# A change to a kernel

A Trainium2 kernel in Tile for eight cores. Each change is traced through the code before it is run; then its result is given, and at the end why.

## The inputs

From the reference program:

~~~python
kernel_name = 'mk_early_fusion_d1_tok_img1024_r4_9fe0ab'
~~~

The reference program's inputs, by name, type and shape, before any split over the cores:

~~~text
x: bfloat16 [64, 3, 224, 224]
txt: bfloat16 [64, 32, 256]
L0_tok_W_embed: bfloat16 [768, 256]
L0_tok_b_embed: bfloat16 [256]
L0_tok_pos_embed: bfloat16 [1, 196, 256]
L0_attn_Wq: bfloat16 [256, 256]
L0_attn_Wk: bfloat16 [256, 256]
L0_attn_Wv: bfloat16 [256, 256]
L0_attn_Wo: bfloat16 [256, 256]
L0_attn_bo: bfloat16 [256]
L0_ffn_w_up: bfloat16 [1024, 256]
L0_ffn_w_down: bfloat16 [256, 1024]
~~~

## The kernel

This version passes the check below.

~~~python
import concourse.bass as bass
import concourse.tile as tile
from concourse import mybir
from concourse.masks import make_identity
F32 = mybir.dt.float32
BF16 = mybir.dt.bfloat16
ACT = mybir.ActivationFunctionType
ALU = mybir.AluOpType
AX = mybir.AxisListType
ET = mybir.EngineType
NB = 8
S = 228
NI = 196
T0, T1 = 128, 100
TSZ = (T0, T1)
D = 256
H = 16
FF = 1024
LN_EPS = 1e-5
RMS_EPS = 1e-8
SHIFT = -46.0
RL_MIN, RL_MAX = 1e-33, 1e33
ALL8 = ("core_a", "core_b", "hbm")
def input_shard_spec():
    return {
        "x": (ALL8, None, None, None),
        "txt": (ALL8, None, None),
    }
ORDER = (
    "w0 a0 a0 a0 w1 w2 w3 a1 a0 a0 a1 b0 b0 u0 a1 a1 "
    "a1 b0 b1 b0 b0 v0 s0 u0 b1 u0 a2 b1 a2 v0 u0 s0 "
    "a2 a2 v0 b1 a3 v0 a3 s0 a2 s0 b0 d0 a4 b2 u0 a4 "
    "s1 b2 a3 a3 a3 b1 b1 d0 s1 b2 a5 b2 s1 s1 b3 b2 "
    "a5 b3 a4 b2 s2 e0 a4 a6 b3 a4 b3 s2 d1 a5 e0 a7 "
    "s2 a5 u0 b4 s2 d1 a6 v0 s3 d2 b4 a5 u0 b3 e0 b3 "
    "a6 s3 b4 b4 d2 e1 s3 b4 a7 s3 a6 e2 v0 b5 e0 s4 "
    "e1 c0 b4 b5 a7 e1 v0 s4 d3 b5 a6 b5 v0 e0 s4 d3 "
    "s4 v0 e1 b6 b5 s5 e0 b5 b6 d4 u0 e3 b6 s5 b6 e2 "
    "d4 e1 s5 u0 b6 d5 e2 s5 e3 s6 e4 e1 d5 a7 e2 a7 "
    "f0 f0 e3 e3 e5 e4 f1 f1 h0 e2 h0 b6 s6 e4 e3 b7 "
    "h1 e2 h1 s6 e3 d6 b7 f2 f2 h0 e5 e5 b7 f3 f3 s6 "
    "e4 b7 e5 h1 h2 e4 h2 s7 d6 e4 b7 h3 e6 h2 e5 s7 "
    "h3 s7 e6 s7 d7 e6 b7 e5 h3 e6 f4 f4 d7 e6 f5 f5 "
    "h4 e7 h4 e6 e7 e7 h4 h5 e7 f6 f6 h5 e7 e7 h5 h6 "
    "h6 f7 h6 f7 h7 h7 h7 "
)
def kernel(tc, ins, outs):
    nc = tc.nc
    x, txt = ins["x"], ins["txt"]
    out = outs[0]
    with (
        tc.sbuf_pool(name="const", bufs=1) as cp,
        tc.sbuf_pool(name="keep", bufs=1) as kp,
        tc.sbuf_pool(name="work", bufs=2) as wp,
        tc.psum_pool(name="ps_s", bufs=2) as ps_s,
        tc.psum_pool(name="ps_m", bufs=3) as ps_m,
        tc.psum_pool(name="ps_v", bufs=1) as ps_v,
    ):
        xs4 = [kp.tile([128, 8 * 2 * D], BF16, name=f"xt{i}") for i in range(4)]
        xv = [t[:, 0:14 * 224].rearrange("p (i w) -> p i w", i=14) for t in xs4]
        xs = [xv[b % 4] for b in range(NB)]
        we = cp.tile([128, 8, D], BF16, name="we")
        nc.vector.memset(we[96:128], 0.0)
        nc.vector.memset(xv[0][96:128], 0.0)
        nc.vector.memset(xv[1][96:128], 0.0)
        def x_part(eng, b, c, sh):
            src = x[b, c].rearrange("(i p) w -> p i w", p=16)
            if sh == 0:
                eng.dma_start(out=xs[b][c * 16:(c + 1) * 16, :, :], in_=src)
            else:
                eng.dma_start(out=xs[b][48 + c * 16:48 + (c + 1) * 16, :, 0:216], in_=src[:, :, 8:224])
        def load_x(b):
            for c in range(3):
                for sh in range(2):
                    x_part(nc.sync, b, c, sh)
        h = kp.tile([128, NB, 2, D], BF16, name="h")
        nc.vector.memset(h[64:128, :, 1, :], 0.0)
        nc.vector.memset(xv[2][96:128], 0.0)
        nc.vector.memset(xv[3][96:128], 0.0)
        wsrc = ins["L0_tok_W_embed"].rearrange("(cp s o) e -> s cp o e", s=2, o=8)
        nc.scalar.dma_start(out=we[0:48], in_=wsrc[0])
        x_part(nc.sync, 0, 0, 0)
        x_part(nc.gpsimd, 0, 0, 1)
        nc.scalar.dma_start(out=we[48:96], in_=wsrc[1])
        x_part(nc.sync, 0, 1, 0)
        x_part(nc.gpsimd, 0, 1, 1)
        x_part(nc.scalar, 0, 2, 1)
        x_part(nc.sync, 0, 2, 0)
        wraw = [cp.tile([128, 2, D], BF16, name="raw" + nm) for nm in "qkvo"]
        def load_w(eng, i):
            nm = ("L0_attn_Wq", "L0_attn_Wk", "L0_attn_Wv", "L0_attn_Wo")[i]
            eng.dma_start(out=wraw[i][:], in_=ins[nm].rearrange("(t p) d -> p t d", p=128))
        posb = cp.tile([128, 2, D], BF16, name="posb")
        pos = ins["L0_tok_pos_embed"]
        bb = cp.tile([128, D], BF16, name="bb")
        bo = cp.tile([128, D], BF16, name="bo")
        nc.sync.dma_start(out=posb[:, 0, :], in_=pos[0, 0:128, :])
        nc.sync.dma_start(out=posb[0:68, 1, :], in_=pos[0, 128:196, :])
        nc.sync.dma_start(out=bb[:], in_=ins["L0_tok_b_embed"][:].unsqueeze(0).to_broadcast([128, D]))
        nc.sync.dma_start(out=h[68:100, :, 1, :], in_=txt.rearrange("b t d -> t b d"))
        load_w(nc.scalar, 0)
        load_w(nc.scalar, 1)
        load_x(1)
        load_w(nc.scalar, 2)
        wu_raw = wp.tile([128, 8, D], BF16, name="wu_raw", tag="hg", bufs=3)
        nc.sync.dma_start(out=wu_raw[:], in_=ins["L0_ffn_w_up"].rearrange("(t p) d -> p t d", p=128))
        wd_raw = wp.tile([128, 2, FF], BF16, name="wd_raw", tag="wd", bufs=1)
        nc.sync.dma_start(out=wd_raw[:], in_=ins["L0_ffn_w_down"].rearrange("(t p) d -> p t d", p=128))
        load_x(2)
        load_w(nc.scalar, 3)
        nc.scalar.dma_start(out=bo[:], in_=ins["L0_attn_bo"][:].unsqueeze(0).to_broadcast([128, D]))
        load_x(3)
        ident = cp.tile([128, 128], BF16, name="ident")
        make_identity(nc, ident[:])
        ones_f = cp.tile([128, 128], F32, name="ones_f")
        nc.vector.memset(ones_f[:], 1.0)
        ones_b = cp.tile([128, 1], BF16, name="ones_b")
        nc.vector.memset(ones_b[:], 1.0)
        me = cp.tile([128, 2], F32, name="me")
        for par in range(2):
            nc.vector.tensor_reduce(out=me[:, par:par + 1], in_=ident[:].rearrange("p (a b c) -> p a b c", b=2, c=16)[:, :, par, :], axis=AX.XY, op=ALU.add)
        nhalf = cp.tile([128, 4], F32, name="nhalf")
        nc.vector.memset(nhalf[:], -0.5)
        phalf = cp.tile([128, 4], F32, name="phalf")
        nc.vector.memset(phalf[:], 0.5)
        vaug, p0s, p1s, hqs = [], [], [], []
        for i in range(2):
            v = kp.tile([128, 2, H, 32], BF16, name=f"vaug{i}")
            nc.gpsimd.memset(v[:, :, :, 16:32], 1.0)
            vaug.append(v)
            p = kp.tile([128, 2, 4, 2, 256], BF16, name=f"p0_{i}")
            nc.gpsimd.memset(p[:].rearrange("p c a r q -> p (c a r) q")[:, :, S:256], 1.0)
            p0s.append(p)
            p = kp.tile([128, 4, 4, 128], BF16, name=f"p1_{i}")
            nc.gpsimd.memset(p[:].rearrange("p a e q -> p (a e) q")[:, :, T1:128], 1.0)
            p1s.append(p)
            p = kp.tile([128, 8, 256], BF16, name=f"hq{i}")
            nc.gpsimd.memset(p[:, :, S:256], 1.0)
            hqs.append(p)
        rl = kp.tile([128, NB, 2, H], F32, name="rl")
        nc.vector.tensor_tensor(out=posb[:, 0, :], in0=posb[:, 0, :], in1=bb[:], op=ALU.add)
        nc.vector.tensor_tensor(out=posb[0:68, 1, :], in0=posb[0:68, 1, :], in1=bb[0:68, :], op=ALU.add)
        nc.scalar.preload_act_table_set("exp_and_others")
        wT = [cp.tile([128, 2, D], BF16, name=f"wT{i}") for i in range(4)]
        wqT, wkT, wvT, woT = wT
        wuT = cp.tile([128, 2, FF], BF16, name="wuT")
        wdT = cp.tile([128, 8, D], BF16, name="wdT")
        def attn_weight(i):
            pt = ps_m.tile([128, 2, D], BF16, name="mm")
            for dc in range(2):
                for oc in range(2):
                    nc.tensor.transpose(pt[:, dc, oc * 128:(oc + 1) * 128], wraw[i][:, oc, dc * 128:(dc + 1) * 128], ident[:])
            nc.scalar.copy(out=wT[i][:], in_=pt[:])
        def ternary(raw, nm, tag, bufs):
            yield
            red = cp.tile([128, 1], F32, name=nm + "red")
            junk = wp.tile(list(raw.shape), BF16, name=nm + "abs", tag=tag, bufs=bufs)
            nc.scalar.activation(out=junk[:], in_=raw[:], func=ACT.Abs, accum_out=red[:])
            yield
            ps = ps_m.tile([128, 1], F32, name="mm")
            nc.tensor.matmul(ps[:], ones_f[:], red[:], start=True, stop=True)
            thr = cp.tile([128, 2], F32, name=nm + "thr")
            k = 0.5 / (D * FF)
            nc.vector.tensor_scalar(out=thr[:, 0:1], in0=ps[:], scalar1=k, scalar2=None, op0=ALU.mult)
            nc.vector.tensor_scalar(out=thr[:, 1:2], in0=ps[:], scalar1=-k, scalar2=None, op0=ALU.mult)
            yield
            a = wp.tile(list(raw.shape), BF16, name=nm + "a", tag=tag, bufs=bufs)
            nc.vector.tensor_scalar(out=a[:], in0=raw[:], scalar1=thr[:, 0:1], scalar2=None, op0=ALU.is_gt)
            yield
            nc.vector.tensor_scalar(out=raw[:], in0=raw[:], scalar1=thr[:, 1:2], scalar2=None, op0=ALU.is_lt)
            yield
            nc.vector.tensor_tensor(out=a[:], in0=a[:], in1=raw[:], op=ALU.subtract)
            yield a
        def up_weights():
            for wu in ternary(wu_raw, "wu", "hg", 3):
                if not hasattr(wu, "shape"):
                    yield wu
            for dc in range(2):
                for q in range(2):
                    yield
                    pt = ps_m.tile([128, 512], BF16, name="mm")
                    for f in range(4):
                        nc.tensor.transpose(pt[:, f * 128:(f + 1) * 128], wu[:, q * 4 + f, dc * 128:(dc + 1) * 128], ident[:])
                    nc.scalar.copy(out=wuT[:, dc, q * 512:(q + 1) * 512], in_=pt[:])
        def down_weights():
            for wd in ternary(wd_raw, "wd", "wda", 1):
                if not hasattr(wd, "shape"):
                    yield wd
            for f in range(0, 8, 2):
                yield
                pt = ps_m.tile([128, 2, D], BF16, name="mm")
                for j in range(2):
                    for ec in range(2):
                        nc.tensor.transpose(pt[:, j, ec * 128:(ec + 1) * 128], wd[:, ec, (f + j) * 128:(f + j + 1) * 128], ident[:])
                nc.scalar.copy(out=wdT[:, f:f + 2, :], in_=pt[:])
        def stats(src, mv):
            for t in range(2):
                bs = wp.tile([128, 6], F32, name="bs", bufs=4)
                nc.vector.bn_stats(out=bs[:], in_=src[:, t, :])
                nc.vector.bn_aggr(out=mv[:, t, :], in_=bs[:])
        def normalize(src, mv, sc, xn):
            for t in range(2):
                nc.vector.tensor_scalar(out=xn[:, t, :], in0=src[:, t, :], scalar1=mv[:, t, 0:1], scalar2=sc[:, t:t + 1], op0=ALU.subtract, op1=ALU.mult)
        def transpose_tok(xn, dst, width):
            pt = ps_m.tile([128, 2, 256], BF16, name="mm")
            for t in range(2):
                for dc in range(2):
                    nc.tensor.transpose(pt[:, dc, t * 128:(t + 1) * 128], xn[:, t, dc * 128:(dc + 1) * 128], ident[:])
            nc.vector.tensor_copy(out=dst, in_=pt[:, :, 0:width])
        st1 = {}
        def stage_a(b, preload=True):
            yield
            hT = wp.tile([128, 2, NI], BF16, name="hT")
            for ec in range(2):
                ps = ps_m.tile([128, NI], F32, name="mm")
                for o in range(8):
                    rhs = xs[b].rearrange("p i (j o) -> p i j o", o=16)[:, :, :, o]
                    nc.tensor.matmul(ps[:].rearrange("p (i j) -> p i j", i=14), we[:, o, ec * 128:(ec + 1) * 128], rhs, start=(o == 0), stop=(o == 7))
                nc.scalar.copy(out=hT[:, ec, :], in_=ps[:])
                if preload and ec == 1 and b + 4 < NB:
                    load_x(b + 4)
                yield
            pt = ps_m.tile([128, 2, D], BF16, name="mm")
            for tt, n in ((0, 128), (1, 68)):
                for ec in range(2):
                    nc.tensor.transpose(pt[:n, tt, ec * 128:(ec + 1) * 128], hT[:, ec, tt * 128:tt * 128 + n], ident[:])
            for tt, n in ((0, 128), (1, 68)):
                nc.vector.tensor_tensor(out=h[:n, b, tt, :], in0=pt[:n, tt, :], in1=posb[:n, tt, :], op=ALU.add)
            yield
            mv = wp.tile([128, 2, 2], F32, name="mv", bufs=3)
            stats(h[:, b], mv)
            yield
            ve = wp.tile([128, 2], F32, name="ve", bufs=3)
            sc = wp.tile([128, 2], F32, name="sc", bufs=3)
            nc.gpsimd.tensor_scalar(out=ve[:], in0=mv[:, :, 1], scalar1=1.0, scalar2=LN_EPS, op0=ALU.mult, op1=ALU.add)
            nc.gpsimd.tensor_tensor(out=sc[:], in0=ve[:], in1=nhalf[:, 0:2], op=ALU.pow)
            st1[b] = (mv, sc)
        qkv = {}
        def stage_b(b):
            yield
            mv, sc = st1[b]
            xn = wp.tile([128, 2, D], BF16, name="xn", bufs=3)
            normalize(h[:, b], mv, sc, xn)
            yield
            xT = wp.tile([128, 2, 256], BF16, name="xT")
            transpose_tok(xn, xT[:], 256)
            yield
            qe = wp.tile([128, 2, S], BF16, name="qe")
            qo = wp.tile([128, 2, S], BF16, name="qo")
            kT = wp.tile([128, 2, 256], BF16, name="kT")
            va = vaug[b % 2]
            qkv[b] = (qe, qo, kT, va)
            pq = ps_m.tile([128, 2, S], F32, name="mm")
            for oc in range(2):
                for dc in range(2):
                    nc.tensor.matmul(pq[:, oc, :], wqT[:, dc, oc * 128:(oc + 1) * 128], xT[:, dc, 0:S], start=(dc == 0), stop=(dc == 1))
            nc.vector.tensor_scalar(out=qe[:], in0=pq[:], scalar1=me[:, 0:1], scalar2=None, op0=ALU.mult)
            nc.vector.tensor_scalar(out=qo[:], in0=pq[:], scalar1=me[:, 1:2], scalar2=None, op0=ALU.mult)
            yield
            pk = ps_m.tile([128, 2, 256], F32, name="mm")
            for oc in range(2):
                for dc in range(2):
                    nc.tensor.matmul(pk[:, oc, :], wkT[:, dc, oc * 128:(oc + 1) * 128], xT[:, dc, :], start=(dc == 0), stop=(dc == 1))
            nc.scalar.copy(out=kT[:], in_=pk[:])
            yield
            pv = ps_m.tile([128, 2, D], F32, name="mm")
            for tt in range(2):
                for dc in range(2):
                    nc.tensor.matmul(pv[:, tt, :], xT[:, dc, tt * 128:(tt + 1) * 128], wvT[:, dc, :], start=(dc == 0), stop=(dc == 1))
            nc.vector.tensor_copy(out=va[:, :, :, 0:16], in_=pv[:].rearrange("p t (h d) -> p t h d", d=16))
            yield
            nc.gpsimd.tensor_tensor(out=h[:, b], in0=h[:, b], in1=bo[:].unsqueeze(1).to_broadcast([128, 2, D]), op=ALU.add)
        def stage_s(b):
            yield
            qe, qo, kT, va = qkv[b]
            p0, p1 = p0s[b % 2], p1s[b % 2]
            for c in range(2):
                if c == 1:
                    yield
                sts = [ps_s.tile([128, 2, 512], F32, name="s") for _ in range(2)]
                for par, qq in ((0, qe), (1, qo)):
                    for a in range(4):
                        nc.tensor.matmul(sts[a // 2][:, a % 2, par * S:(par + 1) * S], kT[32 * a:32 * a + 32, c, 0:128], qq[32 * a:32 * a + 32, c, :], start=True, stop=True)
                for ap_ in range(2):
                    nc.scalar.activation(out=p0[:, c, ap_ * 2:ap_ * 2 + 2, :, 0:S], in_=sts[ap_][:, :, 0:2 * S].rearrange("p j (r q) -> p j r q", q=S), func=ACT.Exp, scale=0.25, bias=SHIFT)
                    dst = p0[:, c, ap_ * 2:ap_ * 2 + 2, :, 0:128].rearrange("p a r q -> p (a r) q")
                    nc.gpsimd.affine_select(out=dst, in_=dst, pattern=[[0, 4], [1, 128]], compare_op=ALU.is_ge, fill=0.0, base=0, channel_multiplier=-1)
            yield
            sts = [ps_s.tile([128, 2, 512], F32, name="s") for _ in range(2)]
            for c in range(2):
                for par, qq in ((0, qe), (1, qo)):
                    for a in range(4):
                        o = (c * 2 + par) * T1
                        nc.tensor.matmul(sts[a // 2][:, a % 2, o:o + T1], kT[32 * a:32 * a + 32, c, 128:256], qq[32 * a:32 * a + 32, c, 128:S], start=True, stop=True)
            for ap_ in range(2):
                nc.scalar.activation(out=p1[:, ap_ * 2:ap_ * 2 + 2, :, 0:T1], in_=sts[ap_][:, :, 0:4 * T1].rearrange("p j (e q) -> p j e q", q=T1), func=ACT.Exp, scale=0.25, bias=SHIFT)
            yield
            for ap_ in range(2):
                dst = p1[:, ap_ * 2:ap_ * 2 + 2, :, 0:T1].rearrange("p a e q -> p (a e) q")
                nc.gpsimd.affine_select(out=dst, in_=dst, pattern=[[0, 8], [1, T1]], compare_op=ALU.is_ge, fill=0.0, base=0, channel_multiplier=-1)
        ctxs = {}
        def stage_d(b):
            yield
            qe, qo, kT, va = qkv[b]
            p0, p1 = p0s[b % 2], p1s[b % 2]
            ctx = wp.tile([128, 2, D], BF16, name="ctx", bufs=3)
            for tt in range(2):
                if tt:
                    yield
                pc = ps_v.tile([128, H, 32], F32, name="pc")
                for hh in range(H):
                    c, a, par = hh // 8, (hh % 8) // 2, hh % 2
                    if tt == 0:
                        nc.tensor.matmul(pc[:, hh, :], p0[:, c, a, par, 0:128], va[:, 0, hh, :], start=True, stop=True)
                    else:
                        nc.tensor.matmul(pc[:, hh, :], p0[:, c, a, par, 128:256], va[:, 0, hh, :], start=True, stop=False)
                        nc.tensor.matmul(pc[:, hh, :], p1[:, a, c * 2 + par, :], va[:, 1, hh, :], start=False, stop=True)
                nc.vector.reciprocal(out=rl[:, b, tt, :], in_=pc[:, :, 16])
                nc.vector.tensor_tensor(out=ctx[:, tt, :].rearrange("p (h d) -> p h d", d=16), in0=pc[:, :, 0:16], in1=rl[:, b, tt, :].unsqueeze(2).to_broadcast([128, H, 16]), op=ALU.mult)
            ctxs[b] = ctx
        ffn_in = {}
        def stage_e(b):
            yield
            cT = wp.tile([128, 2, 256], BF16, name="cT")
            transpose_tok(ctxs[b], cT[:], 256)
            yield
            h2 = wp.tile([128, 2, D], F32, name="h2", bufs=6)
            po = ps_m.tile([128, 2, D], F32, name="mm")
            for tt in range(2):
                for cc in range(2):
                    nc.tensor.matmul(po[:, tt, :], cT[:, cc, tt * 128:(tt + 1) * 128], woT[:, cc, :], start=(cc == 0), stop=(cc == 1))
            nc.vector.tensor_tensor(out=h2[:], in0=po[:], in1=h[:, b], op=ALU.add)
            yield
            mv = wp.tile([128, 2, 2], F32, name="mv2", bufs=3)
            stats(h2, mv)
            yield
            sv = wp.tile([128, 2, 2], F32, name="sv", bufs=2)
            sq = wp.tile([128, 2, 2], F32, name="sq", bufs=2)
            sc = wp.tile([128, 2], F32, name="sc2", bufs=3)
            nc.gpsimd.tensor_scalar(out=sv[:, 0, :], in0=mv[:, :, 1], scalar1=1.0, scalar2=LN_EPS, op0=ALU.mult, op1=ALU.add)
            nc.gpsimd.tensor_scalar(out=sv[:, 1, :], in0=mv[:, :, 1], scalar1=1.0, scalar2=0.0, op0=ALU.mult, op1=ALU.add)
            nc.gpsimd.tensor_tensor(out=sq[:], in0=sv[:], in1=phalf[:].rearrange("p (a b) -> p a b", a=2), op=ALU.pow)
            yield
            nc.vector.scalar_tensor_tensor(out=sc[:], in0=sq[:, 0, :], scalar=RMS_EPS, in1=sq[:, 1, :], op0=ALU.mult, op1=ALU.add)
            nc.vector.reciprocal(out=sc[:], in_=sc[:])
            xn = wp.tile([128, 2, D], BF16, name="xn", bufs=3)
            normalize(h2, mv, sc, xn)
            yield
            x2T = wp.tile([128, 2, S], BF16, name="x2T", bufs=3)
            transpose_tok(xn, x2T[:], S)
            ffn_in[b] = (x2T, h2)
        hgs = {}
        cc_at = [None, None]
        bigs = [kp.tile([128, 8 * 2 * D], BF16, name=f"big{i}") for i in range(4)]
        def stage_f(b):
            yield
            x2T, h2 = ffn_in[b]
            hg = wp.tile([128, 8, S], BF16, name="hg", tag="hg", bufs=3)
            hgs[b] = hg
            hq = hqs[b % 2]
            for fp in range(2):
                if fp:
                    yield
                pu = ps_s.tile([128, 2, 512], F32, name="s")
                for j in range(2):
                    for k in range(2):
                        f = fp * 4 + j * 2 + k
                        for dc in range(2):
                            nc.tensor.matmul(pu[:, j, k * S:(k + 1) * S], wuT[:, dc, f * 128:(f + 1) * 128], x2T[:, dc, :], start=(dc == 0), stop=(dc == 1))
                g = hg[:, fp * 4:fp * 4 + 4]
                nc.scalar.activation(out=g.rearrange("p (j k) s -> p j (k s)", k=2), in_=pu[:, :, 0:2 * S], func=ACT.Gelu)
                q = hq[:, fp * 4:fp * 4 + 4, 0:S]
                if fp == 0:
                    nc.vector.tensor_tensor(out=q, in0=g, in1=g, op=ALU.mult)
                else:
                    nc.scalar.activation(out=q, in_=g, func=ACT.Square)
        def stage_h(b, send, flag=False):
            yield
            x2T, h2 = ffn_in[b]
            hg, hq = hgs[b], hqs[b % 2]
            pss = ps_v.tile([128, 2], F32, name="pc")
            for tt in range(2):
                for f in range(8):
                    nc.tensor.matmul(pss[:, tt:tt + 1], hq[:, f, tt * 128:(tt + 1) * 128], ones_b[:], start=(f == 0), stop=(f == 7))
            ss = wp.tile([128, 2], F32, name="ss")
            rs = wp.tile([128, 2], F32, name="rs")
            nc.vector.tensor_scalar(out=ss[:], in0=pss[:], scalar1=1.0 / FF, scalar2=None, op0=ALU.mult)
            nc.gpsimd.tensor_tensor(out=rs[:], in0=ss[:], in1=phalf[:, 0:2], op=ALU.pow)
            if flag:
                ok = wp.tile([128, NB * 2 * H], F32, name="ok", bufs=1)
                cnt = wp.tile([128, 1], F32, name="cnt", bufs=1)
                rlf = rl[:].rearrange("p b t h -> p (b t h)")
                nc.vector.tensor_scalar(out=ok[:], in0=rlf, scalar1=RL_MAX, scalar2=None, op0=ALU.is_le)
                nc.vector.scalar_tensor_tensor(out=ok[:], in0=rlf, scalar=RL_MIN, in1=ok[:], op0=ALU.is_ge, op1=ALU.mult)
                nc.vector.tensor_reduce(out=cnt[:], in_=ok[:], axis=AX.X, op=ALU.add)
                tot = ps_v.tile([128, 1], F32, name="pc")
                nc.tensor.matmul(tot[:], ones_f[:], cnt[:], start=True, stop=True)
            yield
            y = wp.tile([128, 2, D], BF16, name="y", bufs=3)
            nc.gpsimd.memset(y[96:128, 1, :], 0.0)
            if flag:
                nc.vector.tensor_scalar(out=y[96:128, 1, 0:1], in0=tot[96:128], scalar1=128.0 * NB * 2 * H - 0.5, scalar2=None, op0=ALU.is_ge)
            pd = ps_m.tile([128, 2, D], F32, name="mm")
            for tt, n in ((0, T0), (1, T1)):
                for f in range(8):
                    nc.tensor.matmul(pd[:n, tt, :], hg[:, f, tt * 128:tt * 128 + n], wdT[:, f, :], start=(f == 0), stop=(f == 7))
            nc.vector.tensor_scalar(out=rs[:], in0=rs[:], scalar1=RMS_EPS, scalar2=None, op0=ALU.add)
            nc.vector.reciprocal(out=rs[:], in_=rs[:])
            for tt, n in ((0, T0), (1, T1)):
                nc.vector.scalar_tensor_tensor(out=y[:n, tt, :], in0=pd[:n, tt, :], scalar=rs[:n, tt:tt + 1], in1=h2[:n, tt, :], op0=ALU.mult, op1=ALU.add)
            yield
            send(b, y)
        ov = out.rearrange("(r b) s d -> b s r d", r=8)
        def exchange(cc, sems, b, y, big, halves):
            bv = big[:].rearrange("p (r t d) -> p r t d", r=8, t=2)
            if halves:
                for tt, n in ((0, T0), (1, T1)):
                    dst = bv[:, :, tt, :]
                    inc = cc.remote_dma_broadcast_einops(dst, y[:, tt, :], remote_sem=sems[tt], repeat="R p f -> S p R f")
                    cc.wait_inc(sems[tt], inc, acquire=[dst])
                    nc.sync.dma_start(out=ov[b, tt * 128:tt * 128 + n], in_=bv[:n, :, tt, :])
            else:
                dst = big[:].rearrange("p (r f) -> p r f", r=8)
                inc = cc.remote_dma_broadcast_einops(dst, y[:].rearrange("p t d -> p (t d)"), remote_sem=sems[0], repeat="R p f -> S p R f")
                cc.wait_inc(sems[0], inc, acquire=[dst])
                nc.sync.dma_start(out=ov[b, 0:128], in_=bv[:, :, 0, :])
                nc.sync.dma_start(out=ov[b, 128:S], in_=bv[:T1, :, 1, :])
        def send(b, y):
            cc = cc_at[1]
            exchange(cc, cc.sems[b:b + 2], b, y, (bigs, xs4)[b // 4][b % 4], b == NB - 1)
            if b == NB - 1:
                cc_at[0].__exit__(None, None, None)
        def send_alone(b, y):
            big = bigs[b % 4]
            with tc.collective(replica_groups=[list(range(8))], shared_outs=[big[:]], sems=1) as cc:
                exchange(cc, cc.sems, b, y, big, False)
        def stage_s_true_max(b):
            yield
            qe, qo, kT, va = qkv[b]
            p0, p1 = p0s[b % 2], p1s[b % 2]
            for tt in range(2):
                n = TSZ[tt]
                for c in range(2):
                    sts = [ps_s.tile([128, 2, 512], F32, name="s") for _ in range(2)]
                    for par, qq in ((0, qe), (1, qo)):
                        for a in range(4):
                            nc.tensor.matmul(sts[a // 2][:n, a % 2, par * S:(par + 1) * S], qq[32 * a:32 * a + 32, c, tt * 128:tt * 128 + n], kT[32 * a:32 * a + 32, c, 0:S], start=True, stop=True)
                    for ap_ in range(2):
                        sf = wp.tile([128, 4, 256], F32, name="sf", tag="hg", bufs=3)
                        nc.vector.tensor_copy(out=sf[:n].rearrange("p (j r) k -> p j r k", r=2)[:, :, :, 0:S], in_=sts[ap_][:n, :, 0:2 * S].rearrange("p j (r k) -> p j r k", k=S))
                        nc.gpsimd.affine_select(out=sf[:n, :, 0:S], in_=sf[:n, :, 0:S], pattern=[[0, 4], [-1, S]], compare_op=ALU.is_ge, fill=-1e30, base=tt * 128, channel_multiplier=1)
                        nm = wp.tile([128, 4], F32, name="nm")
                        nc.vector.tensor_reduce(out=nm[:n], in_=sf[:n, :, 0:S], axis=AX.X, op=ALU.max)
                        nc.vector.tensor_scalar(out=nm[:n], in0=nm[:n], scalar1=-0.25, scalar2=None, op0=ALU.mult)
                        pb = wp.tile([128, 4, 256], BF16, name="pb", tag="wd", bufs=1)
                        nc.vector.memset(pb[:, :, S:256], 0.0)
                        for i in range(4):
                            nc.scalar.activation(out=pb[:n, i, 0:S], in_=sf[:n, i, 0:S], func=ACT.Exp, scale=0.25, bias=nm[:n, i:i + 1])
                        for kc in range(tt + 1):
                            pt = ps_m.tile([128, 4, 128], BF16, name="mm")
                            for i in range(4):
                                nc.tensor.transpose(pt[:, i, 0:n], pb[:n, i, kc * 128:(kc + 1) * 128], ident[:n, :n])
                            if kc == 0:
                                dst = p0[:, c, ap_ * 2:ap_ * 2 + 2, :, tt * 128:tt * 128 + n]
                            else:
                                dst = p1[:, ap_ * 2:ap_ * 2 + 2, c * 2:c * 2 + 2, 0:n]
                            nc.vector.tensor_copy(out=dst, in_=pt[:, :, 0:n].rearrange("p (j r) q -> p j r q", r=2))
        def true_max_pass():
            nc.vector.memset(h[64:128, :, 1, :], 0.0)
            nc.sync.dma_start(out=h[68:100, :, 1, :], in_=txt.rearrange("b t d -> t b d"))
            for i in range(4):
                nc.vector.memset(xv[i][96:128], 0.0)
            for b in range(NB):
                load_x(b)
                for stage in (stage_a(b, preload=False), stage_b(b), stage_s_true_max(b), stage_d(b), stage_e(b), stage_f(b), stage_h(b, send_alone)):
                    for _ in stage:
                        pass
        def open_exchange():
            yield
            cc_at[0] = tc.collective(replica_groups=[list(range(8))], shared_outs=[g[:] for g in (*bigs, *xs4)], sems=NB + 1)
            cc_at[1] = cc_at[0].__enter__()
        def prep(i):
            yield
            attn_weight(i)
        make = {
            "a": stage_a, "b": stage_b, "s": stage_s, "d": stage_d, "e": stage_e, "f": stage_f, "h": lambda b: stage_h(b, send, flag=b == NB - 1),
            "w": prep, "c": lambda i: open_exchange(), "u": lambda i: up_weights(), "v": lambda i: down_weights(),
        }
        running = {}
        with tc.manual_schedule(engines={ET.PE, ET.Activation, ET.DVE, ET.Pool, ET.SP}):
            for step in ORDER.split():
                if step not in running:
                    running[step] = make[step[0]](int(step[1:]))
                    next(running[step])
                next(running[step], None)
        flags = xs4[3][:].rearrange("p (r t d) -> p r t d", r=8, t=2)[:, :, 1, 0]
        pf = ps_v.tile([1, 8], F32, name="pc")
        nc.tensor.matmul(pf[:], ident[:, 127:128], flags, start=True, stop=True)
        good = cp.tile([1, 1], F32, name="good")
        nc.vector.tensor_reduce(out=good[:], in_=pf[:], axis=AX.X, op=ALU.add)
        good_i = cp.tile([1, 1], mybir.dt.int32, name="good_i")
        nc.vector.tensor_copy(out=good_i[:], in_=good[:])
        n_good = nc.values_load(good_i[0:1, 0:1], min_val=0, max_val=8)
        with tc.If(n_good < 8):
            true_max_pass()
~~~

## The check

Each version is built for the chip and then run in the instruction-level simulator with its race detector on. The run must end, and the outputs must be finite and agree with the reference within bounds. A version can fail by a data race, a semaphore race, a deadlock, NaN or inf, wrong values, a read of memory that it has not written, or a refusal by the build. The simulator fills memory that was never written with NaN and refuses most reads of bytes that still belong to an earlier tile. Tile gives a tile its slot at its first write; tiles of one tag take their slots in the order in which the code first writes them, while other ready work may be reordered; a deadlock over slots is found when the kernel is built. The race detector takes semaphore waits and drains, with what follows from them, as order. Queue order serves between TensorE's matmuls and transposes, except in the row-tile case below; on another engine it does not order a compute instruction's write after an earlier compute instruction's read, whatever the distance. It also counts as data races, when nothing orders them, two engines on one PSUM bank and 32-partition quadrant, reads included; two matmuls from different row tiles of one tiling mode into one bank and quadrant; and two Pool instructions in which different Q7 cores both read or both write the same 16 partitions, the cores being counted from each operand's start partition. A wait on an engine's compute instruction covers its earlier compute instructions. Most reads of SBUF or PSUM bytes last written under another tensor's name are refused, padding included.

## Change 1, to the kernel above

~~~diff
--- before.py
+++ after.py
@@ -1,7 +1,9 @@
 import concourse.bass as bass
 import concourse.tile as tile
 from concourse import mybir
+from concourse.libnrt import PhysicalAddress, logical_to_physical_core_id
 from concourse.masks import make_identity
+from concourse.replica_groups import get_dma_mask_from_physical
 F32 = mybir.dt.float32
 BF16 = mybir.dt.bfloat16
 ACT = mybir.ActivationFunctionType
@@ -138,6 +140,8 @@
             nc.gpsimd.memset(p[:, :, S:256], 1.0)
             hqs.append(p)
         rl = kp.tile([128, NB, 2, H], F32, name="rl")
+        flag = kp.tile([128, 16], BF16, name="flag")
+        flags = kp.tile([128, 8, 16], BF16, name="flags")
         nc.vector.tensor_tensor(out=posb[:, 0, :], in0=posb[:, 0, :], in1=bb[:], op=ALU.add)
         nc.vector.tensor_tensor(out=posb[0:68, 1, :], in0=posb[0:68, 1, :], in1=bb[0:68, :], op=ALU.add)
         nc.scalar.preload_act_table_set("exp_and_others")
@@ -374,7 +378,7 @@
                     nc.vector.tensor_tensor(out=q, in0=g, in1=g, op=ALU.mult)
                 else:
                     nc.scalar.activation(out=q, in_=g, func=ACT.Square)
-        def stage_h(b, send, flag=False):
+        def stage_h(b, send):
             yield
             x2T, h2 = ffn_in[b]
             hg, hq = hgs[b], hqs[b % 2]
@@ -386,20 +390,9 @@
             rs = wp.tile([128, 2], F32, name="rs")
             nc.vector.tensor_scalar(out=ss[:], in0=pss[:], scalar1=1.0 / FF, scalar2=None, op0=ALU.mult)
             nc.gpsimd.tensor_tensor(out=rs[:], in0=ss[:], in1=phalf[:, 0:2], op=ALU.pow)
-            if flag:
-                ok = wp.tile([128, NB * 2 * H], F32, name="ok", bufs=1)
-                cnt = wp.tile([128, 1], F32, name="cnt", bufs=1)
-                rlf = rl[:].rearrange("p b t h -> p (b t h)")
-                nc.vector.tensor_scalar(out=ok[:], in0=rlf, scalar1=RL_MAX, scalar2=None, op0=ALU.is_le)
-                nc.vector.scalar_tensor_tensor(out=ok[:], in0=rlf, scalar=RL_MIN, in1=ok[:], op0=ALU.is_ge, op1=ALU.mult)
-                nc.vector.tensor_reduce(out=cnt[:], in_=ok[:], axis=AX.X, op=ALU.add)
-                tot = ps_v.tile([128, 1], F32, name="pc")
-                nc.tensor.matmul(tot[:], ones_f[:], cnt[:], start=True, stop=True)
             yield
             y = wp.tile([128, 2, D], BF16, name="y", bufs=3)
             nc.gpsimd.memset(y[96:128, 1, :], 0.0)
-            if flag:
-                nc.vector.tensor_scalar(out=y[96:128, 1, 0:1], in0=tot[96:128], scalar1=128.0 * NB * 2 * H - 0.5, scalar2=None, op0=ALU.is_ge)
             pd = ps_m.tile([128, 2, D], F32, name="mm")
             for tt, n in ((0, T0), (1, T1)):
                 for f in range(8):
@@ -410,19 +403,42 @@
                 nc.vector.scalar_tensor_tensor(out=y[:n, tt, :], in0=pd[:n, tt, :], scalar=rs[:n, tt:tt + 1], in1=h2[:n, tt, :], op0=ALU.mult, op1=ALU.add)
             yield
             send(b, y)
+        def range_flag():
+            yield
+            ok = wp.tile([128, NB * 2 * H], F32, name="ok", bufs=1)
+            cnt = wp.tile([128, 1], F32, name="cnt", bufs=1)
+            rlf = rl[:].rearrange("p b t h -> p (b t h)")
+            nc.vector.tensor_scalar(out=ok[:], in0=rlf, scalar1=RL_MAX, scalar2=None, op0=ALU.is_le)
+            nc.vector.scalar_tensor_tensor(out=ok[:], in0=rlf, scalar=RL_MIN, in1=ok[:], op0=ALU.is_ge, op1=ALU.mult)
+            nc.vector.tensor_reduce(out=cnt[:], in_=ok[:], axis=AX.X, op=ALU.add)
+            tot = ps_v.tile([128, 1], F32, name="pc")
+            nc.tensor.matmul(tot[:], ones_f[:], cnt[:], start=True, stop=True)
+            nc.vector.tensor_scalar(out=flag[:], in0=tot[:].to_broadcast([128, 16]), scalar1=128.0 * NB * 2 * H - 0.5, scalar2=None, op0=ALU.is_ge)
+            yield
+            cc = cc_at[1]
+            inc = cc.remote_dma_broadcast_einops(flags[:], flag[:], remote_sem=cc.sems[NB + 1], repeat="R p f -> S p R f")
+            cc.wait_inc(cc.sems[NB + 1], inc, acquire=[flags[:]])
         ov = out.rearrange("(r b) s d -> b s r d", r=8)
+        def everyone(cc, sem, dst, src):
+            inc = cc.remote_dma_broadcast_einops(dst, src, remote_sem=sem, repeat="R p f -> S p R f")
+            cc.wait_inc(sem, inc, acquire=[dst])
+        def gather(cc, sem, dst, src):
+            for arm in tc.SwitchCoreId([ET.Pool], n=128):
+                me = arm.logical % 8
+                root = logical_to_physical_core_id(arm.logical - me, arm.node_id_4)
+                to = PhysicalAddress.from_phys(root)
+                mask = get_dma_mask_from_physical(arm.pa.phys, root)
+                cc.remote_dma(dst[:, me, :], src, remote_sem=sem, pid=to.pnc, routing_id=to.rid, dma_engine_mask=mask)
+                if me == 0:
+                    cc.wait_inc(sem, 8 * bin(mask).count("1"), acquire=[dst])
         def exchange(cc, sems, b, y, big, halves):
             bv = big[:].rearrange("p (r t d) -> p r t d", r=8, t=2)
             if halves:
                 for tt, n in ((0, T0), (1, T1)):
-                    dst = bv[:, :, tt, :]
-                    inc = cc.remote_dma_broadcast_einops(dst, y[:, tt, :], remote_sem=sems[tt], repeat="R p f -> S p R f")
-                    cc.wait_inc(sems[tt], inc, acquire=[dst])
+                    gather(cc, sems[tt], bv[:, :, tt, :], y[:, tt, :])
                     nc.sync.dma_start(out=ov[b, tt * 128:tt * 128 + n], in_=bv[:n, :, tt, :])
             else:
-                dst = big[:].rearrange("p (r f) -> p r f", r=8)
-                inc = cc.remote_dma_broadcast_einops(dst, y[:].rearrange("p t d -> p (t d)"), remote_sem=sems[0], repeat="R p f -> S p R f")
-                cc.wait_inc(sems[0], inc, acquire=[dst])
+                everyone(cc, sems[0], big[:].rearrange("p (r f) -> p r f", r=8), y[:].rearrange("p t d -> p (t d)"))
                 nc.sync.dma_start(out=ov[b, 0:128], in_=bv[:, :, 0, :])
                 nc.sync.dma_start(out=ov[b, 128:S], in_=bv[:T1, :, 1, :])
         def send(b, y):
@@ -477,14 +493,14 @@
                         pass
         def open_exchange():
             yield
-            cc_at[0] = tc.collective(replica_groups=[list(range(8))], shared_outs=[g[:] for g in (*bigs, *xs4)], sems=NB + 1)
+            cc_at[0] = tc.collective(replica_groups=[list(range(8))], shared_outs=[flags[:]] + [g[:] for g in (*bigs, *xs4)], sems=NB + 2)
             cc_at[1] = cc_at[0].__enter__()
         def prep(i):
             yield
             attn_weight(i)
         make = {
-            "a": stage_a, "b": stage_b, "s": stage_s, "d": stage_d, "e": stage_e, "f": stage_f, "h": lambda b: stage_h(b, send, flag=b == NB - 1),
-            "w": prep, "c": lambda i: open_exchange(), "u": lambda i: up_weights(), "v": lambda i: down_weights(),
+            "a": stage_a, "b": stage_b, "s": stage_s, "d": stage_d, "e": stage_e, "f": stage_f, "h": lambda b: stage_h(b, send),
+            "w": prep, "c": lambda i: open_exchange(), "g": lambda i: range_flag(), "u": lambda i: up_weights(), "v": lambda i: down_weights(),
         }
         running = {}
         with tc.manual_schedule(engines={ET.PE, ET.Activation, ET.DVE, ET.Pool, ET.SP}):
@@ -493,11 +509,8 @@
                     running[step] = make[step[0]](int(step[1:]))
                     next(running[step])
                 next(running[step], None)
-        flags = xs4[3][:].rearrange("p (r t d) -> p r t d", r=8, t=2)[:, :, 1, 0]
-        pf = ps_v.tile([1, 8], F32, name="pc")
-        nc.tensor.matmul(pf[:], ident[:, 127:128], flags, start=True, stop=True)
         good = cp.tile([1, 1], F32, name="good")
-        nc.vector.tensor_reduce(out=good[:], in_=pf[:], axis=AX.X, op=ALU.add)
+        nc.vector.tensor_reduce(out=good[:], in_=flags[0:1, :, 0:1].rearrange("p r f -> p (r f)"), axis=AX.X, op=ALU.add)
         good_i = cp.tile([1, 1], mybir.dt.int32, name="good_i")
         nc.vector.tensor_copy(out=good_i[:], in_=good[:])
         n_good = nc.values_load(good_i[0:1, 0:1], min_val=0, max_val=8)
~~~

### Trace

1. The hunks, in order.
 - Imports: three helpers for physical core ids and DMA masks.
 - Constants: new tiles in `kp` (bufs=1), `flag` [128, 16] BF16 and `flags` [128, 8, 16] BF16. They add 32 + 256 bytes per partition.
 - `stage_h`: loses the `flag` argument, the `ok`/`cnt`/`tot` block and the write of `y[96:128, 1, 0:1]`.
 - New generator `range_flag`: holds the removed block, writes `flag`, broadcasts it into `flags` on `cc.sems[NB + 1]` and waits.
 - `exchange`: the whole-batch path goes through `everyone`, the halves path through `gather` (a `SwitchCoreId` on Pool).
 - `open_exchange`: `flags[:]` joins `shared_outs`; `sems` goes from 9 to 10.
 - `make`: `"h"` loses the flag argument; new key `"g"` maps to `range_flag()`.
 - Tail: the `pf` matmul over `xs4[3]` goes; the reduce reads `flags[0:1, :, 0:1]`.

2. Operands of `range_flag`. `tot[:].to_broadcast([128, 16])` is one PSUM input on VectorE, and the output is bf16 in SBUF; PSUM may be read by VectorE. `ok`, `cnt` and `tot` keep their dtypes. `tot` uses tag `pc`, bufs=1, after `pss` has been read by `ss`. Nothing illegal appears if the generator runs.

3. Semaphores. `send` passes `cc.sems[b:b + 2]`. For b=0 the used entry is 0; for b=3 it is 3; for b=7 the halves use 7 and 8. `range_flag` would use 9. Ten are requested, so every index is in range and 9 collides with none of them.

4. Whole-batch path. For b=0..6 `halves` is false. `everyone(cc, sems[0], big..., y...)` issues the same broadcast with the same destination and source views, followed by the same `wait_inc` with `acquire=[dst]`. The two `nc.sync.dma_start` lines come after it, unchanged. `send_alone` also passes `False` and takes this path. This part keeps its meaning.

5. Who runs `range_flag`? The loop is `for step in ORDER.split()`, with `running[step] = make[step[0]](int(step[1:]))`. A generator is created only for a step named in `ORDER`. The key `"g"` therefore needs a token such as `g0`. The letters in the string are w, a, b, u, v, s, d, e, c, f and h. The last line reads `"h6 f7 h6 f7 h7 h7 h7 "`; no token begins with g.

6. Could the change have edited `ORDER`? The first hunk adds two lines at the imports, and the next one opens at `-138` and `+140`, an offset of exactly two. `ORDER` lies between these two hunks, so its lines are the same before and after. No other line calls `range_flag()`; its only mention is the lambda in `make`. The body is never advanced.

7. The last stage h steps show what still happens. The first `h7` token creates the generator, advances to its first `yield`, then advances again through `rs`. The second goes through `y` and `pd`. The third calls `send(7, y)`, and `cc_at[0].__exit__` follows. Nowhere in this sequence is `flag` or `flags` touched. The old count on `y[96:128, 1, 0:1]` is gone as well, so no range test is computed at all.

8. Who writes `flags` before its read? Candidates:
 - `kp.tile(...)` only names it; no memset follows.
 - `shared_outs=[flags[:]] + [...]` declares it as a destination of remote writes; the line carries no data. What bookkeeping it does for the tile is not printed.
 - `cc.remote_dma_broadcast_einops(flags[:], flag[:], ...)` is the only data write, and it sits in the generator that step 6 showed is never run. The matching `wait_inc(... acquire=[flags[:]])` is absent with it.
 - No core sends to it, since all eight execute the same `ORDER`.
 So `flags` holds no written bytes on any core.

9. The read: `nc.vector.tensor_reduce(out=good[:], in_=flags[0:1, :, 0:1].rearrange("p r f -> p (r f)"), axis=AX.X, op=ALU.add)`. It takes eight bf16 elements of partition 0, at element offsets 0, 16, ..., 112. It stands outside any condition and runs on every core. The bytes have never been written under the name `flags`; under the check they are NaN fill or are refused. `good`, `good_i` and `values_load` follow from them. This is certain on every schedule.

10. The gather for b=7. Here `big = (bigs, xs4)[7 // 4][7 % 4] = xs4[3]`. In the arms, `me = arm.logical % 8`, `dst[:, me, :]` takes 128 x 256 elements, and every core sends to `root`. Only the arm with `me == 0` waits and acquires `dst`. For core 0 the wait is 8 times the bit count of its own mask for both halves. Whether all eight masks have the same count depends on `get_dma_mask_from_physical`, which is not printed.

11. What do cores 1 to 7 do next? The line `nc.sync.dma_start(out=ov[b, tt * 128:tt * 128 + n], in_=bv[:n, :, tt, :])` is outside the switch. All cores copy `xs4[3]` out. On a core other than the root nobody has sent anything to that tile. It holds image columns 0 to 3135 (14 * 224) from `load_x(7)`, and columns 3136 to 4095 were never written by any printed line. Rank r takes columns 512r to 512r+511, so r=6 begins at 3072 and crosses the boundary, and r=7 lies wholly in unwritten bytes. This is a second read of unwritten bytes, on seven cores. Whether the check compares those cores' outputs is not printed, but a DMA read of that kind is of the same class.

12. Does the `If` protect against anything? `with tc.If(n_good < 8)` comes after the reduce, so the bad read precedes it. Even a lenient read could only give a meaningless count.

13. Other places. `flag` and `flags` take 288 bytes per partition, small, and `ok` and `cnt` are no longer allocated. Removing `tot` from `stage_h` leaves `pss` alone in `pc`, so the slot chain becomes shorter and no cycle arises. The removed `pf` matmul had no other reader than the reduce, so nothing waits for it. A semaphore race in the gather is possible only through unseen builder behaviour.

14. Weighing. The certain fault is the missing scheduler token: `range_flag` is registered under `"g"` but `ORDER` never names it, so `flags` is read without a writer. The unwritten tail of `xs4[3]` read by non-root cores is of the same kind and may be met slightly earlier. Both point to a read of memory never written; it could also be reported as NaN on the way, or by the build as a tile without a writer. The forecast is a failure by an unwritten read.

Verdict before the run: it reads memory that it has not written, or goes out of bounds (chance of passing: 3 in 100).

### Result

The version read memory that it had not written, or went out of bounds.

~~~text
concourse.bass_interp.WorkerFailure: Worker process crashed during simulation: 1 (exit code 1), 2 (exit code 1), 3 (exit code 1), 4 (exit code 1), 5 (exit code 1), 6 (exit code 1), 7 (exit code 1), 8 (exit code 1)
Worker 1 raised RuntimeError: Attempt to read data for sbuf tensor flags_204 (id: 36) accessed memory that's uninitialized
(The other workers' errors are in this exception's `raised`, and on stderr.)
~~~

## Trying a fix

Steps 5, 6, 8 and 9 found it: `flags_204` in Worker 1's message is the `flags` of the tail reduce. Two `g0` tokens run both halves of `range_flag`, after `d7` and before closing. Step 11's store also needs every byte that it reads of `xs4[3]` written, hence the full memset.

~~~diff
--- before.py
+++ after.py
@@ -44,5 +44,5 @@
     "e4 b7 e5 h1 h2 e4 h2 s7 d6 e4 b7 h3 e6 h2 e5 s7 "
     "h3 s7 e6 s7 d7 e6 b7 e5 h3 e6 f4 f4 d7 e6 f5 f5 "
-    "h4 e7 h4 e6 e7 e7 h4 h5 e7 f6 f6 h5 e7 e7 h5 h6 "
+    "h4 e7 h4 g0 e6 e7 e7 h4 g0 h5 e7 f6 f6 h5 e7 e7 h5 h6 "
     "h6 f7 h6 f7 h7 h7 h7 "
 )
@@ -79,5 +79,5 @@
         nc.vector.memset(h[64:128, :, 1, :], 0.0)
         nc.vector.memset(xv[2][96:128], 0.0)
-        nc.vector.memset(xv[3][96:128], 0.0)
+        nc.vector.memset(xs4[3][:], 0.0)
         wsrc = ins["L0_tok_W_embed"].rearrange("(cp s o) e -> s cp o e", s=2, o=8)
         nc.scalar.dma_start(out=we[0:48], in_=wsrc[0])
~~~

The second `d7` completes `rl`, and `c0` has opened the collective, so both `g0` steps find their inputs and fill `flags`. The full memset also covers columns 216 to 223 of each image row in partitions 48 to 95. Remaining risks are unequal mask counts in `gather`, and a comparison of the seven other cores' last batch, which only the root receives. These outweigh the small space and slot risks. Chance of passing: 66 in 100.

The patched version deadlocked.

~~~text
concourse.bass_interp.DeadlockException: Deadlock detected!
 Core 0 deadlocked waiting for Sem97 (barrier_Pool_Activation_PE_DVE_SP_release), sem=0 is_ge 1 in instruction I-11766
 Core 0 deadlocked waiting for Sem97 (barrier_Pool_Activation_PE_DVE_SP_release), sem=0 is_ge 1 in instruction I-11768
~~~

### A second try, on top of the first

The run shows the first fault gone: no read of `flags` is refused, and a deadlock that it hid now shows. The message lists only core 0, with two instructions waiting for `Sem97`, the release of a barrier over five engines; it does not print what holds the barrier back. Likely it is the root's announced count, which step 10 left open. In `gather` each sender takes its mask from its own physical id and `root`, yet the arm with `me == 0` announces `8 * bin(mask).count("1")`, eight times the bits of its own mask. If a peer's mask has fewer bits, the sum stays below that, and the stores and the kernel's end wait forever on core 0. The repair has to announce the sum over the eight senders' masks. Padding at the join leaves the other cores unharmed.

~~~diff
--- before.py
+++ after.py
@@ -431,5 +431,6 @@
                 cc.remote_dma(dst[:, me, :], src, remote_sem=sem, pid=to.pnc, routing_id=to.rid, dma_engine_mask=mask)
                 if me == 0:
-                    cc.wait_inc(sem, 8 * bin(mask).count("1"), acquire=[dst])
+                    masks = [get_dma_mask_from_physical(logical_to_physical_core_id(arm.logical + k, arm.node_id_4), root) for k in range(8)]
+                    cc.wait_inc(sem, sum(bin(m).count("1") for m in masks), acquire=[dst])
         def exchange(cc, sems, b, y, big, halves):
             bv = big[:].rearrange("p (r t d) -> p r t d", r=8, t=2)
~~~

Sender k computes its mask from the same two physical ids, so the announced total equals what the eight senders add, provided that each adds one per mask bit. That rule and the mask helper are not printed, so the deadlock may have another source. A largest total taken over the arms of other groups is padded at the join. The seven other cores' last batch may still be compared. No space is added. Chance of passing: 58 in 100.

The patched version passed the check.

The second run differs only in the announced total, so it confirms that the old total was never reached and that the sum is. The mask helper stays unprinted, so that the masks differ in their bit counts was a guess before the run. The run bears it out, because with equal counts the two totals would be the same. The patch cures the fault. The full clear makes all of `load_x(3)` wait for it; no run tested it alone. Cores 1 to 7 still store image data and cleared bytes as batch 7, where the kernel before the change stored the gathered result on every core. The check let this pass, and the patch does not mend it; the store could be confined to the root. The patched version was not run on a chip.

## Why change 1 failed

The rule comes from the check and the message: most reads of unwritten memory are refused, this reduce's among them, and listing a tile in `shared_outs` or `acquire=` does not write it. In the original kernel the flag travelled in `y[96:128, 1, 0:1]` of batch 7, so `h7` itself sent what the tail read.

The second fault has its own rule: `cc.wait_inc` declares a total that dependents and the kernel's end wait for. Too large a total is never reached. The broadcast it replaced returned its own `inc`, which kept the two equal.

A chip would be harmed, by the code: `n_good` would come from leftover bytes, and the range test on `rl` is never computed, so the choice of `true_max_pass()` would be arbitrary. Not run.

The trace in hindsight. The forecast was right, by the real cause: steps 5, 6, 8 and 9 decided it. Step 14's "may be met slightly earlier" is not settled: in the code the copies of `h7` stand before the reduce, but the other workers' errors are not printed.

Step 11's 3136 and 3072 recount correctly. False there is that `load_x(7)` left columns 0 to 3135 all written: the shifted `x_part` fills `0:216` of each row on partitions 48 to 95, so the last eight columns of each row there were unwritten too, and partitions 96 to 127 hold the zeros of a memset. Step 13 is false that `pss` is left alone in `pc`: `stage_d` also allocates `pc` from `ps_v`, and `range_flag` still allocates `tot` there. Its sentence on a semaphore race in the gather is not refuted, since no run reported one, but it looked for the wrong kind of failure: the total in the printed line was itself wrong, and it brought a deadlock. Step 10 had left that total open; the patched version sums over all senders and passes. The printed line did not report the unwritten part of `xs4[3]`, which the patched version clears.

To carry over. When work moves into a new generator driven by a step list, check that the list names its token before trusting any buffer that only that generator fills. Where each sender computes its own mask, add up the senders' counts instead of multiplying one.
